# A change to a kernel

A Trainium2 kernel in raw Bass. Each change is traced through the code before it is run; then its result is given, and at the end why.

## The reference

~~~python
import numpy as np
import jax
import jax.numpy as jnp
def _softmax(x, axis=-1):
    return jax.nn.softmax(x, axis=axis)
def _gelu(x):
    return jax.nn.gelu(x, approximate=True)
def _silu(x):
    return jax.nn.silu(x)
def _sigmoid(x):
    return jax.nn.sigmoid(x)
def _layernorm(x, axis=-1, eps=1e-05):
    m = jnp.mean(x, axis=axis, keepdims=True)
    v = jnp.var(x, axis=axis, keepdims=True)
    return (x - m) / jnp.sqrt(v + eps)
def _scatter_add(tgt, idx, src, axis=0):
    return tgt.at[idx].add(src)
def _segment_sum(src, seg, n):
    return jax.ops.segment_sum(src, seg, n)
kernel_name = 'mk_gnn_resnorm_d2_gnn_r32_aef2bf'
def setup_inputs(seed: int=0):
    np.random.seed(seed)
    _w = jnp.asarray
    def _rec_inputs():
        import jax
        import jax.numpy as jnp
        _gk = jax.random.key(seed)
        x = -7.329e-05 + 0.9999 * jax.random.normal(jax.random.fold_in(_gk, 1), (50000, 256), jnp.float32)
        src = jax.random.randint(jax.random.fold_in(_gk, 2), (25000,), 0, 50000, jnp.int32)
        dst = jnp.minimum((50000 * jax.random.uniform(jax.random.fold_in(_gk, 3), (25000,)) ** 2.0).astype(jnp.int32), 49999)
        _o = jnp.argsort(dst, stable=True)
        src = src[_o]
        dst = dst[_o]
        edge_attr_64 = -9.77346e-05 + 0.999888 * jax.random.normal(jax.random.fold_in(_gk, 12), (25000, 64), jnp.float32)
        return (x, src, dst, edge_attr_64)
    x, src, dst, edge_attr_64 = _rec_inputs()
    def _L0_gnn_setup():
        import jax, jax.numpy as jnp
        import numpy as np
        DIM = 256
        HIDDEN = 256
        NUM_ENT = 6250
        NUM_TRI = 6250
        NUM_EDGES = 18750
        key = jax.random.key(seed)
        k1, k2, k3, k4, k5 = jax.random.split(key, 5)
        entity_emb = jax.random.normal(k1, (NUM_ENT, DIM), dtype=jnp.float32)
        src_idx = jax.random.randint(k2, (NUM_EDGES,), 0, NUM_ENT, dtype=jnp.int64)
        dst_idx = jax.random.randint(k3, (NUM_EDGES,), 0, NUM_TRI, dtype=jnp.int64)
        entity_triangle_index = jnp.stack([src_idx, dst_idx], axis=0)
        bound = 1.0 / np.sqrt(DIM)
        W = jax.random.uniform(k4, (HIDDEN, DIM), minval=-bound, maxval=bound, dtype=jnp.float32)
        b = jax.random.uniform(k5, (HIDDEN,), minval=-bound, maxval=bound, dtype=jnp.float32)
        return {'entity_emb': entity_emb, 'entity_triangle_index': entity_triangle_index, 'num_triangles': NUM_TRI, 'W': W, 'b': b}
    _L0_gnn_all = _L0_gnn_setup()
    _L0_gnn_in = {k: v for k, v in _L0_gnn_all.items() if k in ('W', 'b')}
    del _L0_gnn_all
    def _L1_gnn_setup():
        import jax, jax.numpy as jnp
        import numpy as np
        ALPHA = 0.2
        key = jax.random.key(seed)
        ks = jax.random.split(key, 6)
        N, E, F_IN, F_OUT, E_DIM = (50000, 25000, 256, 256, 64)
        h = jax.random.normal(ks[0], (N, F_IN), dtype=jnp.float32)
        e_feat = jax.random.normal(ks[1], (E, E_DIM), dtype=jnp.float32)
        W = jax.random.normal(ks[2], (F_OUT, F_IN), dtype=jnp.float32) * (1.0 / np.sqrt(F_IN))
        A = jax.random.normal(ks[3], (1, 2 * F_OUT + E_DIM), dtype=jnp.float32) * 0.05
        src = jax.random.randint(ks[4], (E,), 0, N, dtype=jnp.int32)
        dst = jax.random.randint(ks[5], (E,), 0, N, dtype=jnp.int32)
        return {'h': h, 'e_feat': e_feat, 'W': W, 'A': A, 'src': src, 'dst': dst}
    _L1_gnn_all = _L1_gnn_setup()
    _L1_gnn_in = {k: v for k, v in _L1_gnn_all.items() if k in ('W', 'A')}
    del _L1_gnn_all
    return {'x': x, 'src': src, 'dst': dst, 'edge_attr_64': edge_attr_64, 'L0_gnn_W': _L0_gnn_in['W'], 'L0_gnn_b': _L0_gnn_in['b'], 'L1_gnn_W': _L1_gnn_in['W'], 'L1_gnn_A': _L1_gnn_in['A']}
def reference(x, src, dst, edge_attr_64, L0_gnn_W, L0_gnn_b, L1_gnn_W, L1_gnn_A):
    import jax
    import jax.numpy as jnp
    def _L0_gnn_ref(entity_emb, entity_triangle_index, num_triangles, W, b):
        import jax, jax.numpy as jnp
        import numpy as np
        DIM = 256
        HIDDEN = 256
        NUM_ENT = 6250
        NUM_TRI = 6250
        NUM_EDGES = 18750
        src_idx = entity_triangle_index[0]
        dst_idx = entity_triangle_index[1]
        msgs = entity_emb[src_idx]
        agg = jax.ops.segment_sum(msgs, dst_idx, num_segments=num_triangles)
        counts = jax.ops.segment_sum(jnp.ones((src_idx.shape[0],), dtype=entity_emb.dtype), dst_idx, num_segments=num_triangles)
        agg = jnp.where(counts[:, None] > 0, agg / jnp.maximum(counts, 1.0)[:, None], agg)
        tri_out = jax.nn.relu(agg @ W.T + b)
        return tri_out
    def _L1_gnn_ref(h, e_feat, W, A, src, dst):
        import jax, jax.numpy as jnp
        import numpy as np
        ALPHA = 0.2
        N = h.shape[0]
        F_OUT = W.shape[0]
        z = h @ W.T
        z_src = z[src]
        z_dst = z[dst]
        a_src, a_dst, a_e = (A[0, :F_OUT], A[0, F_OUT:2 * F_OUT], A[0, 2 * F_OUT:])
        logits = z_src @ a_src + z_dst @ a_dst + e_feat @ a_e
        e = jax.nn.leaky_relu(logits, ALPHA)
        m = jax.ops.segment_max(e, dst, num_segments=N)
        ex = jnp.exp(e - m[dst])
        denom = jax.ops.segment_sum(ex, dst, num_segments=N)
        alpha = ex / denom[dst]
        h_out = jax.ops.segment_sum(alpha[:, None] * z_src, dst, num_segments=N)
        return h_out
    edge_index = jnp.stack([src, dst])
    x = _layernorm(x + _L0_gnn_ref(x, edge_index, 50000, L0_gnn_W, L0_gnn_b), axis=-1)
    x = _layernorm(x + _L1_gnn_ref(x, edge_attr_64, L1_gnn_W, L1_gnn_A, src, dst), axis=-1)
    return x
_drawn_inputs = setup_inputs
def setup_inputs(seed=0):
    import zlib
    import numpy as np
    out = dict(_drawn_inputs(seed))
    spreads = {}
    factors = {'L0_gnn_b': 2.703}
    for name, (base, spread) in spreads.items():
        noise = np.random.default_rng([zlib.crc32(name.encode()), seed]).standard_normal(out[name].shape)
        drawn = base * np.exp(spread * noise) if base else spread * noise
        out[name] = jnp.asarray(drawn.astype(out[name].dtype))
    for name, factor in factors.items():
        out[name] = (out[name] * factor).astype(out[name].dtype)
    return out
~~~

## The kernel

This version passes the check below. Parts that the changes do not touch are left out, as marked.

~~~python
from contextlib import ExitStack
import numpy as np
import concourse.bass as bass
from concourse import mybir
F32 = mybir.dt.float32
BF16 = mybir.dt.bfloat16
I32 = mybir.dt.int32
ALU = mybir.AluOpType
ACT = mybir.ActivationFunctionType
P = 128
N, D, E, DE = 50000, 256, 25000, 64
HALVES = D // P
GT = 7
TILES = 196
GROUPS = TILES // GT
GE = GT * P
EPAD = TILES * P
HT = TILES // 2
RB = 14
HB = RB // 2
BLOCK = P * RB
LAST_BLOCK = N - BLOCK
EPS = 1e-5
ALPHA = 0.2
BIG = 1e37
PAD_DST = 65535
FAR = 65536
CODE = P + 1
assert BLOCK * (GROUPS - 1) < N <= BLOCK * GROUPS and GROUPS % 2 == 0 and TILES == GROUPS * GT
DMA = 16
def gnn_kernel(nc, x, src_line, src_lane, dst_framed, dst_lane, dst_next_lane, code_step, attr_lane,
               w0_t, w1_t, w1, b0, att, out):
    table = nc.dram_tensor("row_table", (N + EPAD, D), F32).ap()
    by_edge = nc.dram_tensor("rows_by_edge", (GROUPS, P, GT * D), F32).ap()
    lead_line = nc.dram_tensor("lead_line", (EPAD,), F32).ap()
# ... lines 36 to 39 left out
    src_ordered = nc.dram_tensor("src_ordered", (EPAD, 1), I32).ap()
    dst_ordered = nc.dram_tensor("dst_ordered", (P + EPAD + 1,), I32).ap()
    dst_by_rank = nc.dram_tensor("dst_by_rank", (EPAD, 1), I32).ap()
    attr_ordered = nc.dram_tensor("attr_ordered", (EPAD, DE), F32).ap()
# ... lines 44 to 48 left out
    def block_of(blocks, whole, g, half):
        if isinstance(g, int) and g == GROUPS - 1:
            return whole[LAST_BLOCK:N, :].rearrange("(p r) d -> p (r d)", r=RB)[:, half * HB * D:(half + 1) * HB * D]
        return blocks[g][:, half * HB * D:(half + 1) * HB * D]
    def is_group(g):
        return not isinstance(g, int) or 0 <= g < GROUPS
    def wait(engine, semaphore, count):
        if not isinstance(count, int) or count > 0:
            engine.wait_ge(semaphore, count)
    def every_group(engine, turn, apart=2):
        for g in (0, 1):
            turn(g, g, 0)
        with engine.Fori(1, (GROUPS - apart) // 2) as i:
            for s in range(2):
                turn(2 * i + s, s, i)
        for g in range(GROUPS - apart, GROUPS):
            turn(g, g % 2, g // 2)
    ctx = ExitStack()
    with ctx:
        def sb(name, shape, dt=F32):
            return ctx.enter_context(nc.sbuf_tensor(name, shape, dt))
        def ps(name, shape, dt=F32):
            return ctx.enter_context(nc.psum_tensor(name, shape, dt))
        def sem(name):
            return ctx.enter_context(nc.semaphore(name))
        def pair(name):
            return [sem(f"{name}{s}") for s in range(2)]
# ... lines 76 to 129 left out
        XB = RB * D
        arena = sb("arena", [P, 6 * XB])
        x_in = arena[:, 0:2 * XB].rearrange("p (s r d) -> p s r d", s=2, r=RB)
        x_one = arena[:, 2 * XB:4 * XB].rearrange("p (s r d) -> p s r d", s=2, r=RB)
        x_two = arena[:, 4 * XB:6 * XB].rearrange("p (s r d) -> p s r d", s=2, r=RB)
        n_stats = sb("n_stats", [P, RB, 6])
        n_twice = sb("n_twice", [P, RB])
        n_gap = sb("n_gap", [P, RB])
        n_sq = sb("n_sq", [P, RB])
        n_part = sb("n_part", [P, RB])
        n_var = sb("n_var", [P, 2, RB])
        n_inv = sb("n_inv", [P, 2, RB])
        n_rstd = sb("n_rstd", [P, 2, RB])
        n_bias = sb("n_bias", [P, 2, RB])
        taken = [0]
        def view(parts, *shape):
            n = int(np.prod(shape))
            a = arena[0:parts, taken[0]:taken[0] + n]
            taken[0] += n
            if len(shape) == 2:
                a = a.rearrange("p (a b) -> p a b", a=shape[0])
            return a
        def rows(parts=HT):
            return view(parts, 2, P)
        a_dst, a_prev, a_next, a_up, a_up_next = (rows().bitcast(I32) for _ in range(5))
        ban_f, ban_r, nolead_f, nolead_r = rows(), rows(), rows(), rows()
        r_a, r_b, r_c, r_d, r_e, r_f = (rows() for _ in range(6))
        zeros_r, ones_r = rows(), rows()
        r_int, r_int2 = rows().bitcast(I32), rows().bitcast(I32)
        code_sb = view(HT, 2, 2)
        whole = view(1, 4, TILES)
        chain_row = view(1, TILES + 2)
        l_a, l_b = view(P, TILES), view(P, TILES)
        l_next, l_src = (view(P, TILES).bitcast(I32) for _ in range(2))
        w1_nat = view(P, HALVES, D)
        w1_sb = view(P, HALVES, D)
        dst_float = view(P, TILES)
        attr_sb = view(P, 2, GT * DE)
        att_wide = view(P, 4, P)
        finished = view(P, 2 * GT, D)
        LINE = HT * P
        half_line = arena[:, 0:LINE]
        half_out = arena[:, LINE:LINE + LINE // 2].bitcast(BF16)
        rank_f = arena[:, LINE + LINE // 2:LINE + LINE // 2 + 3 * TILES].rearrange("p (c t) -> p c t", c=3)
        rank_i = arena[:, LINE + LINE // 2 + 3 * TILES:LINE + LINE // 2 + 4 * TILES].bitcast(I32)
        attr_tile = dst_rows_sb[:, 0, 0, 0:DE]
        before_lane = dst_rows_sb[:, 0, 1, 0:P]
        ps_t = ps("ps_t", [P, 2, 512])
        ps_y = ps("ps_y", [P, 2, 512])
        ps_d = ps("ps_d", [P, 3, 512])
        ps_m = ps("ps_m", [P, 512])
        loaded = sem("loaded")
        consts_ready = sem("consts_ready")
        dve_step = sem("dve_step")
        wide_ready = sem("wide_ready")
        u_ready = sem("u_ready")
        tails_ready = sem("tails_ready")
        tails_row = sem("tails_row")
        chain_ready = sem("chain_ready")
        chain_cols = sem("chain_cols")
        flip_ready = sem("flip_ready")
        flipped = sem("flipped")
        exp_ready = sem("exp_ready")
        exp_done = sem("exp_done")
        disorder_counted = sem("disorder_counted")
        disorder_ready = sem("disorder_ready")
        half_loaded = sem("half_loaded")
        half_ranked = sem("half_ranked")
        rank_step = sem("rank_step")
        before_ready = sem("before_ready")
        ranked = sem("ranked")
        attr_tile_loaded = sem("attr_tile_loaded")
        pair_staged = sem("pair_staged")
        moved = sem("moved")
        framed = sem("framed")
        leads_ready = sem("leads_ready")
        leads_stored = sem("leads_stored")
        reloaded = sem("reloaded")
        setup_done = sem("setup_done")
        src_staged = sem("src_staged")
        gathers_open = sem("gathers_open")
        moves_open = sem("moves_open")
        x_loaded = pair("x_loaded")
        one_stored = pair("one_stored")
        two_stored = pair("two_stored")
        x_shifted, n_stat, n_aggr, n_vars = sem("x_shifted"), sem("n_stat"), sem("n_aggr"), sem("n_vars")
        n_inv_ready, n_rstd_ready, n_bias_ready = sem("n_inv_ready"), sem("n_rstd_ready"), sem("n_bias_ready")
        x_normed = sem("x_normed")
        search_ready, match_done = sem("search_ready"), sem("match_done")
        row_loaded = pair("row_loaded")
        row_kept = pair("row_kept")
        row_staged, row_dotted, logit_done = sem("row_staged"), sem("row_dotted"), sem("logit_done")
        row_turned = sem("row_turned")
        row_turn_copied = sem("row_turn_copied")
        row_projecting = sem("row_projecting")
        row_projected = sem("row_projected")
        attr_loaded = pair("attr_loaded")
        attr_scaled = sem("attr_scaled")
        class Layer:
            def __init__(self, tag):
                self.line_loaded = pair(tag + "_line_loaded")
                self.src_loaded = pair(tag + "_src_loaded")
                self.dst_loaded = pair(tag + "_dst_loaded")
                self.stored = pair(tag + "_stored")
                self.select_ready = sem(tag + "_select_ready")
                self.t_ready = sem(tag + "_t_ready")
                self.t_copied = sem(tag + "_t_copied")
                self.y_ready = sem(tag + "_y_ready")
                self.y_copied = sem(tag + "_y_copied")
                self.y_used = sem(tag + "_y_used")
                self.summed = sem(tag + "_summed")
                self.stat = sem(tag + "_stat")
                self.aggr = sem(tag + "_aggr")
                self.vars = sem(tag + "_vars")
                self.inv_ready = sem(tag + "_inv_ready")
                self.rstd_ready = sem(tag + "_rstd_ready")
                self.bias_ready = sem(tag + "_bias_ready")
                self.normed = sem(tag + "_normed")
                self.staged = sem(tag + "_staged")
        one, two = Layer("a"), Layer("b")
        block = ctx.enter_context(nc.Block())
        SETUP_LOADS = 16
        RELOADS = 10
        @block.sync
        def _(sp):
            def load(dst, src, done=loaded):
                sp.dma_start(dst, src, allow_slow_non_contiguous=True).then_inc(done, DMA)
            def rows_from(framed_line, at):
                return framed_line[at:at + EPAD].rearrange("(h t e) -> t h e", h=2, e=P)
            def load_rows(framed_line, done):
                for rows_sb, at in ((a_dst, P), (a_prev, P - 1), (a_next, P + 1), (a_up, 0), (a_up_next, 1)):
                    load(rows_sb, rows_from(framed_line, at), done)
            load_rows(dst_framed, loaded)
            for dst, src in (
                (w0_sb[:], w0_t.rearrange("(h p) n -> p h n", p=P)),
                (w1_nat, w1.rearrange("(h p) n -> p h n", p=P)),
                (b0_all[:], b0.partition_broadcast(P)),
                (att_cols[:], att[0:2 * D].rearrange("(c p) -> p c", p=P)),
                (att_edge[:], att[2 * D:2 * D + DE].partition_broadcast(P)),
                (src_idx[:], src_lane), (dst_l[:], dst_lane), (l_next, dst_next_lane), (code_sb, code_step),
                (src_ordered.rearrange("e o -> (e o)"), src_line), (dst_ordered, dst_framed),
            ):
                load(dst, src)
            sp.wait_ge(disorder_ready, 1)
            disorder = sp.value_load(disorder_sb[0:1, 0:1], min_val=0, max_val=EPAD)
            with sp.If(disorder > 0):
                sp.wait_ge(loaded, SETUP_LOADS * DMA)
                for h in range(2):
                    if h:
                        sp.wait_ge(half_ranked, h)
                    load(half_line.bitcast(I32), dst_framed[P + h * LINE:P + (h + 1) * LINE].partition_broadcast(P),
                         half_loaded)
                sp.wait_ge(before_ready, 2)
                load(attr_tile, attr_lane[:, 0, :], attr_tile_loaded)
                with sp.Fori(1, TILES) as t:
# ... lines 285 to 299 left out
            def load_line(ly, g, s, with_src):
                wait(sp, ly.y_ready, GT * (g - 1))
                sp.dma_start(carries[P - 1:P, s, :], lead_groups[g]).then_inc(ly.line_loaded[s], DMA)
                sp.dma_start(dst_line_sb[:, s, :], dst_groups[g].partition_broadcast(P)).then_inc(ly.line_loaded[s], DMA)
                if with_src:
                    sp.dma_start(src_line_sb[:, s, :], src_groups[g].partition_broadcast(HT)).then_inc(ly.line_loaded[s], DMA)
            def half_of(a, s, half):
                return a[:, s, half * HB:(half + 1) * HB].rearrange("p r d -> p (r d)")
            def load_x(g, s, half):
                sp.dma_start(half_of(x_in, s, half), block_of(x_blocks, x, g, half)).then_inc(x_loaded[s], DMA)
            def store_x(g, s, half):
                sp.wait_ge(x_normed, 2 * g + half + 1)
                sp.sem_inc(moves_open, 1)
                if isinstance(g, int) and g == GROUPS - 1 and half == 0:
                    sp.wait_ge(one_stored[1 - s], DMA * GROUPS)
                    sp.wait_ge(two_stored[1 - s], DMA * GROUPS)
                sp.dma_start(block_of(t_blocks, table[0:N, :], g, half), half_of(x_one, s, half)).then_inc(one_stored[s], DMA)
                sp.dma_start(block_of(o_blocks, out, g, half), half_of(x_two, s, half)).then_inc(two_stored[s], DMA)
            def store_rep(g, s):
                sp.wait_ge(one.normed, g + 1)
                sp.dma_start(rep_blocks[g], dst_rows_sb[:, s].rearrange("p k d -> p (k d)")).then_inc(one.stored[s], DMA)
# ... lines 321 to 334 left out
                load_x(s, s, 0)
            load_x(0, 0, 1)
            every_group(sp, move_one, 4)
            store_x(GROUPS - 1, 1, 1)
            store_rep(GROUPS - 1, 1)
            for s in range(2):
                sp.wait_ge(one_stored[s], DMA * GROUPS)
                sp.wait_ge(two_stored[s], DMA * GROUPS)
            sp.dma_start(w1_sb, w1_t.rearrange("(h p) n -> p h n", p=P)).then_inc(loaded, DMA)
            def attr_and_keep(ordered):
                def turn(g, s, it):
                    wait(sp, logit_done, g - 1)
                    if ordered:
                        sp.dma_start(attr_sb[:, s, :].rearrange("p (k f) -> p k f", k=GT),
                                     attr_ordered_groups[g]).then_inc(attr_loaded[s], DMA)
                    else:
                        sp.dma_start(attr_sb[:, s, :], attr_groups[g]).then_inc(attr_loaded[s], DMA)
                    keep(g - 1, 1 - s)
                return turn
            def keep(g, s):
                if is_group(g):
                    sp.wait_ge(row_projected, GT * (g + 1))
                    sp.dma_start(by_edge[g], proj[:, s * GT:(s + 1) * GT].rearrange("p k d -> p (k d)")).then_inc(row_kept[s], DMA)
            with sp.If(disorder > 0):
                every_group(sp, attr_and_keep(True))
            with sp.Else():
                every_group(sp, attr_and_keep(False))
            keep(GROUPS - 1, 1)
            def load_two(g, s, it):
                load_line(two, g, s, False)
                wait(sp, two.y_ready, GT * (g - 1))
                sp.dma_start(src_rows_sb[:, s].rearrange("p k d -> p (k d)"), by_edge[g]).then_inc(two.src_loaded[s], DMA)
                wait(sp, two.summed, g - 1)
                sp.dma_start(dst_rows_sb[:, s].rearrange("p k d -> p (k d)"), rep_blocks[g]).then_inc(two.dst_loaded[s], DMA)
            for s in range(2):
                sp.wait_ge(row_kept[s], DMA * GROUPS // 2)
                sp.wait_ge(one.stored[s], DMA * GROUPS // 2)
            sp.wait_ge(row_dotted, GROUPS)
            every_group(sp, load_two)
        @block.gpsimd
        def _(pool):
            nc.gpsimd.memset(ident[:], 0.0).then_inc(consts_ready, 1)
            nc.gpsimd.memset(dst_rows_sb[:], 0.0).then_inc(consts_ready, 1)
            nc.gpsimd.memset(zeros_r, 0.0).then_inc(consts_ready, 1)
            nc.gpsimd.memset(ones_r, 1.0).then_inc(consts_ready, 1)
            nc.gpsimd.iota(lane_code[:], [[GT, P]], base=1, channel_multiplier=0,
                           allow_small_or_imprecise_dtypes=True).then_inc(consts_ready, 1)
            pool.wait_ge(consts_ready, 5)
            nc.gpsimd.affine_select(out=ident[:], in_=ident[:], compare_op=ALU.not_equal, fill=1.0,
                                    base=0, pattern=[[-1, P]], channel_multiplier=1).then_inc(consts_ready, 1)
            nc.gpsimd.memset(carried[:], 0.0).then_inc(consts_ready, 1)
            nc.gpsimd.memset(carries[:], 0.0).then_inc(consts_ready, 1)
            pool.wait_ge(disorder_ready, 1)
            pool_disorder = pool.value_load(disorder_sb[0:1, 0:1], min_val=0, max_val=EPAD)
            with pool.If(pool_disorder > 0):
                pool.wait_ge(loaded, SETUP_LOADS * DMA)
                nc.gpsimd.memset(before_lane, 1.0).then_inc(before_ready, 1)
                pool.wait_ge(before_ready, 1)
                nc.gpsimd.affine_select(out=before_lane, in_=before_lane, compare_op=ALU.is_gt, fill=0.0,
                                        base=0, pattern=[[-1, P]], channel_multiplier=1).then_inc(before_ready, 1)
                pool.wait_ge(ranked, 1)
                pool.sem_inc(gathers_open, 1)
                with pool.Fori(1, TILES + 1) as n:
                    for c, what in enumerate((rank_i, src_idx, dst_l)):
                        nc.gpsimd.tensor_copy(tile_now[:, c:c + 1], what[:, bass.ds(n - 1, 1)]).then_inc(pair_staged, 1)
                    pool.wait_ge(pair_staged, 3 * n)
                    pool.sem_inc(gathers_open, 1)
                    pool.wait_ge(attr_tile_loaded, DMA * n)
                    pool.sem_inc(gathers_open, 1)
                    for into, rows_in in ((src_ordered, tile_now[:, 1:2]), (dst_by_rank, tile_now[:, 2:3]),
                                          (attr_ordered, attr_tile)):
                        pool.indirect_dma_start(
                            out=into, out_offset=bass.IndirectOffsetOnAxis(ap=tile_now[:, 0:1], axis=0),
                            in_=rows_in, in_offset=None, bounds_check=EPAD - 1, oob_is_err=False).then_inc(moved, DMA)
                    pool.wait_ge(moved, 3 * DMA * n)
                    pool.sem_inc(gathers_open, 1)
            pool.wait_ge(setup_done, 1)
            def gather(dst, src, idx, k, bound, done_sem):
                pool.indirect_dma_start(
                    out=dst, out_offset=None, in_=src,
                    in_offset=bass.IndirectOffsetOnAxis(ap=idx[:, k:k + 1], axis=0),
                    bounds_check=bound, oob_is_err=False).then_inc(done_sem, DMA)
            def gather_src(g, s, it):
                wait(pool, one.src_loaded[s], GT * DMA * it)
                nc.gpsimd.tensor_copy(idx_now[:, s, 0, :], src_idx[:, bass.ds(g * GT, GT)]).then_inc(src_staged, 1)
                wait(pool, one.t_ready, GT * (g - 1))
                pool.wait_ge(src_staged, g + 1)
                pool.sem_inc(gathers_open, 1)
                for k in range(GT):
                    gather(src_rows_sb[:, s, k, :], x, idx_now[:, s, 0], k, N - 1, one.src_loaded[s])
            def gather_dst(g, s, it):
                wait(pool, one.dst_loaded[s], GT * DMA * it)
                nc.gpsimd.tensor_copy(idx_now[:, s, 1, :], rep_idx[:, bass.ds(g * GT, GT)]).then_inc(one.staged, 1)
                wait(pool, one.stored[s], DMA * it)
                pool.wait_ge(one.staged, g + 1)
                pool.sem_inc(gathers_open, 1)
                for k in range(GT):
                    gather(dst_rows_sb[:, s, k, :], x, idx_now[:, s, 1], k, N - 1, one.dst_loaded[s])
            def gathers_one(g, s, it):
                if is_group(g + 1):
                    gather_src(g + 1, 1 - s, it + s)
                gather_dst(g, s, it)
            gather_src(0, 0, 0)
            every_group(pool, gathers_one)
            for s in range(2):
                pool.wait_ge(one_stored[s], DMA * GROUPS)
                pool.wait_ge(one.stored[s], DMA * GROUPS // 2)
            pool.wait_ge(match_done, GROUPS + 1)
            def gather_row(g, s, it):
                wait(pool, row_loaded[s], GT * DMA * it)
                nc.gpsimd.tensor_copy(idx_now[:, s, 0, :], row_idx[:, bass.ds(g * GT, GT)]).then_inc(row_staged, 1)
                pool.wait_ge(row_staged, g + 1)
                wait(pool, row_dotted, g - 1)
                pool.sem_inc(gathers_open, 1)
                for k in range(GT):
                    wait(pool, row_turned, GT * (g - 2) + k + 1)
                    pool.sem_inc(gathers_open, 1)
                    gather(src_rows_sb[:, s, k, :], table, idx_now[:, s, 0], k, N + EPAD - 1, row_loaded[s])
            pool.wait_ge(one.t_ready, TILES)
            for s in range(2):
                pool.wait_ge(one.src_loaded[s], GT * DMA * GROUPS // 2)
                pool.wait_ge(one.dst_loaded[s], GT * DMA * GROUPS // 2)
            every_group(pool, gather_row)
            for s in range(2):
                pool.wait_ge(two_stored[s], DMA * GROUPS)
                pool.wait_ge(row_loaded[s], GT * DMA * GROUPS // 2)
            def scatter(g, s, it):
                wait(pool, two.stored[s], GT * DMA * it)
                nc.gpsimd.tensor_copy(idx_now[:, s, 1, :], rep_idx[:, bass.ds(g * GT, GT)]).then_inc(two.staged, 1)
                pool.wait_ge(two.staged, g + 1)
                pool.wait_ge(two.normed, GT * (g + 1))
                pool.sem_inc(gathers_open, 1)
                for k in range(GT):
                    pool.indirect_dma_start(
                        out=out, out_offset=bass.IndirectOffsetOnAxis(ap=idx_now[:, s, 1, k:k + 1], axis=0),
                        in_=finished[:, s * GT + k, :], in_offset=None,
                        bounds_check=N - 1, oob_is_err=False).then_inc(two.stored[s], DMA)
            every_group(pool, scatter)
            for s in range(2):
                pool.wait_ge(two.stored[s], GT * DMA * GROUPS // 2)
        @block.tensor
        def _(pe):
            pe.wait_ge(disorder_counted, 1)
            nc.tensor.matmul(ps_m[0:1, 0:1], disorder_by[:], ones_sum[:], start=True, stop=True).then_inc(disorder_counted, 1)
            pe.wait_ge(wide_ready, 1)
            for j in range(2):
                for h in range(HALVES):
                    last = nc.tensor.matmul(ps_y[:, j, 0:D], att_wide[:, 2 * j + h, :], w1_nat[:, h, :],
                                            start=h == 0, stop=h == HALVES - 1)
            last.then_inc(u_ready, 1)
            def scan_turns(n, row, tail):
                pe.wait_ge(tails_ready, n + 1)
                for h in range(2):
# ... lines 488 to 495 left out
            def to_lanes(n, row):
                pe.wait_ge(flip_ready, n + 1)
                for h in range(2):
                    last = nc.tensor.transpose(ps_m[:, h * HT:(h + 1) * HT], row[:, h, :], ident[0:HT, 0:HT])
                last.then_inc(flipped, 1)
            def to_rows(n, lanes):
                pe.wait_ge(flip_ready, n + 1)
                for h in range(2):
                    last = nc.tensor.transpose(ps_m[0:HT, h * P:(h + 1) * P], lanes[:, h * HT:(h + 1) * HT], ident[:])
                last.then_inc(flipped, 1)
            def wholes_to_row(n):
                pe.wait_ge(flip_ready, n + 1)
                for j, (row, tail) in enumerate(((lead_f, P - 1), (lead_r, 0))):
                    for h in range(2):
                        last = nc.tensor.transpose(ps_m[0:1, j * TILES + h * HT:j * TILES + (h + 1) * HT],
                                                   row[:, h, tail:tail + 1], ident[0:HT, 0:HT])
                last.then_inc(flipped, 1)
# ... lines 513 to 524 left out
            def slot_of(s, k):
                return (GT * s + k) % 2
            def project(g, s, k, w, t_copied, y_copied, stop):
                slot = slot_of(s, k)
                pe.wait_ge(t_copied, GT * g + k + 1)
                wait(pe, y_copied, GT * g + k - 1)
                for h in range(HALVES):
                    last = nc.tensor.matmul(ps_y[:, slot, 0:D], sums_t[:, slot, h * P:(h + 1) * P], w[:, h, :],
                                            start=h == 0, stop=stop and h == HALVES - 1)
                return last
# ... lines 535 to 537 left out
                def sums(k):
                    wait(pe, one.t_copied, GT * g + k - 1)
                    for h in range(HALVES):
                        last = nc.tensor.matmul(ps_t[:, slot_of(s, k), h * P:(h + 1) * P],
                                                src_rows_sb[:, s, k, h * P:(h + 1) * P],
                                                same[:, s, k * P:(k + 1) * P], start=True, stop=True)
                    last.then_inc(one.t_ready, 1)
                def finish(k):
                    slot = slot_of(s, k)
                    project(g, s, k, w0_sb, one.t_copied, one.y_copied, False)
                    nc.tensor.matmul(ps_y[:, slot, 0:D], same[:, s, k * P:(k + 1) * P], b0_all[:], start=False, stop=False)
                    wait(pe, one.y_copied, GT * g + k)
                    nc.tensor.matmul(ps_y[:, slot, 0:D], carries[:, s, k * P:(k + 1) * P], carried[:, 1 - slot, :],
                                     start=False, stop=True).then_inc(one.y_ready, 1)
# ... lines 552 to 559 left out
                def turn(k):
                    wait(pe, row_turn_copied, GT * g + k - 1)
                    for h in range(HALVES):
                        last = nc.tensor.transpose(ps_t[:, slot_of(s, k), h * P:(h + 1) * P],
                                                   src_rows_sb[:, s, k, h * P:(h + 1) * P], ident[:])
                    last.then_inc(row_turned, 1)
                def finish(k):
                    project(g, s, k, w1_sb, row_turn_copied, row_projected, True).then_inc(row_projecting, 1)
# ... lines 568 to 602 left out
            def slot_of(s, k):
                return (GT * s + k) % 2
# ... lines 605 to 615 left out
            def node_rstd(g):
                wait(act, x_normed, 2 * g)
                act.wait_ge(n_inv_ready, g + 1)
                nc.scalar.activation(n_rstd[:], n_inv[:], ACT.Sqrt).then_inc(n_rstd_ready, 1)
# ... lines 620 to 630 left out
            def edge_rstd(ly, g, each):
                wait(act, ly.normed, each * g)
                act.wait_ge(ly.inv_ready, g + 1)
                nc.scalar.activation(e_rstd[:], e_inv[:], ACT.Sqrt).then_inc(ly.rstd_ready, 1)
            def edge_norm(g, s):
                act.wait_ge(one.bias_ready, g + 1)
                for k in range(GT):
                    last = nc.scalar.activation(dst_rows_sb[:, s, k, :], proj[:, GT * s + k, :], ACT.Identity,
                                                bias=e_bias[:, k:k + 1], scale=e_rstd[:, k:k + 1])
                last.then_inc(one.normed, 1)
# ... lines 641 to 673 left out
            def copy_two(g, s, k):
                wait(act, two.normed, GT * (g - 2) + k + 1)
                act.wait_ge(two.y_ready, GT * g + k + 1)
                last = nc.scalar.copy(proj[:, GT * s + k, :], ps_y[:, slot_of(s, k), 0:D])
                if k == GT - 1:
                    last = nc.scalar.copy(carried[:, 0, :], ps_y[:, slot_of(s, k), 0:D])
                last.then_inc(two.y_copied, 1)
            def norm_two(g, s, k):
                if k == 0:
                    act.wait_ge(two.bias_ready, g + 1)
                nc.scalar.activation(finished[:, s * GT + k, :], proj[:, GT * s + k, :], ACT.Identity,
                                     bias=e_bias[:, k:k + 1], scale=e_rstd[:, k:k + 1]).then_inc(two.normed, 1)
            def turn_two(g, s, it):
                for k in range(GT + 1):
                    if k < GT and is_group(g - 1):
                        norm_two(g - 1, 1 - s, k)
                    if k and is_group(g + 1):
                        copy_two(g + 1, 1 - s, k - 1)
                edge_rstd(two, g, GT)
                wait(act, two.stored[s], GT * DMA * it)
            for k in range(GT):
                copy_two(0, 0, k)
            every_group(act, turn_two)
            for k in range(GT):
                norm_two(GROUPS - 1, 1, k)
        @block.vector
        def _(dve):
            v = nc.vector
            steps = [0]
            def link(ins):
                steps[0] += 1
                ins.then_inc(dve_step, 1)
                dve.wait_ge(dve_step, steps[0])
            def link_all(instructions):
                for ins in instructions:
                    steps[0] += 1
                    ins.then_inc(dve_step, 1)
                dve.wait_ge(dve_step, steps[0])
            def seg_scan(n, vals, into, reverse, biggest):
                flags = (ban_r if reverse else ban_f) if biggest else (keep_r if reverse else keep_f)
                leads = (nolead_r if reverse else nolead_f) if biggest else (lead_r if reverse else lead_f)
                whole_row = whole[:, 2 * biggest + reverse, :]
                start = -BIG if biggest else 0.0
                op0, op1 = (ALU.add, ALU.max) if biggest else (ALU.mult, ALU.add)
                way = slice(None, None, -1) if reverse else slice(None)
                for h in range(2):
                    last = v.tensor_tensor_scan(into[:, h, way], flags[:, h, way], vals[:, h, way], start, op0, op1)
                last.then_inc(tails_ready, 1)
                row = chain_row[:, 0:TILES] if reverse else chain_row[:, 1:TILES + 1]
                link(v.memset(chain_row[:, TILES:TILES + 1] if reverse else chain_row[:, 0:1], start))
                dve.wait_ge(tails_row, n + 1)
                v.tensor_tensor_scan(row[:, way], whole_row[:, way], ps_m[0:1, 0:TILES][:, way], start,
                                     op0, op1).then_inc(chain_ready, 1)
                dve.wait_ge(chain_cols, n + 1)
                link_all(v.scalar_tensor_tensor(into[:, h, :], leads[:, h, :], ps_m[0:HT, 256 + h:257 + h],
                                                into[:, h, :], op0, op1) for h in range(2))
            def copy_wholes(n):
                dve.wait_ge(flipped, n + 1)
                for j in range(2):
                    v.tensor_copy(whole[:, j, :], ps_m[0:1, j * TILES:(j + 1) * TILES])
                link_all(v.tensor_scalar(whole[:, 2 + j, :], ps_m[0:1, j * TILES:(j + 1) * TILES], 1.0, BIG,
                                         ALU.subtract, ALU.mult) for j in range(2))
            def order_edges():
                own = rank_f[:, 2, :]
                dve.wait_ge(before_ready, 2)
                v.tensor_copy(dst_score[:], dst_l[:]).then_inc(rank_step, 1)
                for h in range(2):
                    dve.wait_ge(half_loaded, DMA * (h + 1))
                    base = 1 + h * (1 + TILES + HT)
                    v.tensor_copy(half_line, half_line.bitcast(I32)).then_inc(rank_step, 1)
                    dve.wait_ge(rank_step, base + 1)
                    def count(t, done):
                        v.tensor_scalar(half_out, half_line, dst_score[:, bass.ds(t, 1)], None, ALU.is_lt, ALU.add,
                                        accum_out=rank_f[:, h, bass.ds(t, 1)]).then_inc(rank_step, 1)
                        dve.wait_ge(rank_step, done)
                    def count_own(n, first, start):
                        count(first + n - 1, start + 2 * n - 1)
                        tile = half_line[:, bass.ds((n - 1) * P, P)]
                        v.scalar_tensor_tensor(half_out[:, 0:P], tile, dst_score[:, bass.ds(first + n - 1, 1)], before_lane,
                                               ALU.is_equal, ALU.mult, accum_out=own[:, bass.ds(first + n - 1, 1)])
                        v.tensor_scalar(tile, tile, -0.5, None, ALU.add).then_inc(rank_step, 1)
                        dve.wait_ge(rank_step, start + 2 * n)
                    if h == 0:
                        with dve.Fori(1, HT + 1) as n:
                            count_own(n, 0, base + 1)
                        with dve.Fori(1, HT + 1) as n:
                            count(HT + n - 1, base + 1 + 2 * HT + n)
                    else:
                        with dve.Fori(1, HT + 1) as n:
                            count(n - 1, base + 1 + n)
                        with dve.Fori(1, HT + 1) as n:
                            count_own(n, HT, base + 1 + HT)
                    v.memset(e_tmp[:], 0.0).then_inc(half_ranked, 1)
                last = 1 + 2 * (1 + TILES + HT)
                v.tensor_tensor(own, own, rank_f[:, 0, :], ALU.add).then_inc(rank_step, 1)
                dve.wait_ge(rank_step, last + 1)
                v.tensor_tensor(rank_i, own, rank_f[:, 1, :], ALU.add).then_inc(ranked, 1)
                dve.wait_ge(reloaded, RELOADS * DMA)
            dve.wait_ge(loaded, SETUP_LOADS * DMA)
            dve.wait_ge(consts_ready, 8)
            link(v.memset(ones_sum[:], 1.0))
            link(v.tensor_tensor(r_a, a_prev, a_dst, ALU.is_gt))
            v.tensor_reduce(disorder_by[:], r_a, axis=mybir.AxisListType.XY, op=ALU.add).then_inc(disorder_counted, 1)
            dve.wait_ge(disorder_counted, 2)
            v.tensor_copy(disorder_sb[:], ps_m[0:1, 0:1]).then_inc(disorder_ready, 1)
            dve.wait_ge(disorder_ready, 1)
            dve_disorder = dve.value_load(disorder_sb[0:1, 0:1], min_val=0, max_val=EPAD)
            with dve.If(dve_disorder > 0):
                order_edges()
            link_all((
                v.tensor_scalar(relu_b0[:], b0_all[:], 0.0, None, ALU.max),
                v.tensor_tensor(keep_f, a_dst, a_prev, ALU.is_equal),
                v.tensor_tensor(keep_r, a_dst, a_next, ALU.is_equal),
                v.tensor_tensor(rep_l[:], dst_l[:], l_next, ALU.not_equal),
                v.tensor_scalar(src_next1[:], src_idx[:], 1.0, None, ALU.add),
                v.tensor_copy(tile_first[:], a_dst[:, :, 0]),
                v.tensor_scalar(r_b, a_dst, 1.0, None, ALU.add),
                v.tensor_scalar(r_c, a_up, 1.0, None, ALU.add),
                v.tensor_tensor(r_d, a_dst, a_next, ALU.not_equal),
                v.tensor_tensor(r_e, a_up, a_up_next, ALU.not_equal),
            ))
            v.tensor_copy(att_wide, att_cols[:].unsqueeze(2).to_broadcast([P, 4, P])).then_inc(wide_ready, 1)
            link_all(v.tensor_tensor_scan(into[:, h, way], keep[:, h, way], zeros_r[:, h, :], 1.0, ALU.mult, ALU.add)
                     for into, keep, way in ((lead_f, keep_f, slice(None)), (lead_r, keep_r, slice(None, None, -1)))
                     for h in range(2))
            v.memset(l_b, 0.0).then_inc(leads_ready, 1)
            dve.wait_ge(leads_ready, 1)
            v.memset(l_b, 0.0).then_inc(flip_ready, 1)
            link_all((v.tensor_tensor(r_b, r_b, r_d, ALU.mult), v.tensor_tensor(r_c, r_c, r_e, ALU.mult)))
            link(v.tensor_tensor(r_b, r_b, r_c, ALU.subtract))
            link(v.tensor_copy(r_int, r_b))
            link(v.tensor_single_scalar(r_int2, r_int, 255, ALU.bitwise_and))
            link(v.tensor_copy(r_c, r_int2))
            link_all((
                v.tensor_tensor(step_hi[:, :, 0:P], r_b, r_c, ALU.subtract),
                v.tensor_copy(step_lo[:, :, 0:P], r_c),
                v.tensor_copy(step_hi[:, :, P], code_sb[:, :, 0]),
                v.tensor_copy(step_lo[:, :, P], code_sb[:, :, 1]),
                v.tensor_scalar(l_a, rep_l[:], -1.0, -float(FAR), ALU.add, ALU.mult),
            ))
            link(v.tensor_tensor(rep_idx[:], l_a, dst_l[:], ALU.add))
            copy_wholes(0)
            seg_scan(0, ones_r, r_a, 0, 0)
            v.tensor_copy(r_f, r_a).then_inc(flip_ready, 1)
            dve.wait_ge(flipped, 2)
            link(v.reciprocal(per_count[:], ps_m[:, 0:TILES]))
            dve.wait_ge(u_ready, 1)
            link_all((v.tensor_copy(u_src[:], ps_y[:, 0, 0:D]), v.tensor_copy(u_dst[:], ps_y[:, 1, 0:D])))
            v.reduce_sum(u_sum[:], u_dst[:], axis=mybir.AxisListType.X).then_inc(setup_done, 1)
            dve.wait_ge(setup_done, 1)
            def cols(a, g):
                return a[:, bass.ds(g * GT, GT)]
            def col(a, g, k):
                return a[:, bass.ds(g * GT + k, 1)]
            def selectors(g, s, it):
                dve.wait_ge(one.line_loaded[s], 3 * DMA * (it + 1))
                wait(dve, one.y_ready, GT * (g - 1))
                wait(dve, search_ready, g - 1)
                v.tensor_tensor(same[:, s, :].rearrange("p (k e) -> p k e", k=GT),
                                dst_line_sb[:, s, :].rearrange("p (k e) -> p k e", k=GT),
                                cols(dst_l, g).unsqueeze(2).to_broadcast([P, GT, P]), ALU.is_equal)
                for h in range(2):
                    last = v.tensor_scalar(below[:, h, s, :], src_line_sb[:, s, :], tile_first[:, h:h + 1], None, ALU.is_ge)
                last.then_inc(one.select_ready, 1)
            def aggregate(stats, twice, gap, sq, part, stat, aggr, g):
                dve.wait_ge(stat, g + 1)
                v.tensor_tensor(twice[:], stats[:, :, 1], stats[:, :, 4], ALU.add)
                v.tensor_tensor(sq[:], stats[:, :, 2], stats[:, :, 5], ALU.add)
                v.tensor_tensor(gap[:], stats[:, :, 1], stats[:, :, 4], ALU.subtract).then_inc(aggr, 1)
                dve.wait_ge(aggr, 3 * g + 1)
                v.scalar_tensor_tensor(gap[:], gap[:], 0.25, gap[:], ALU.mult, ALU.mult).then_inc(aggr, 1)
                dve.wait_ge(aggr, 3 * g + 2)
                v.scalar_tensor_tensor(part[:], sq[:], 1.0 / D, gap[:], ALU.mult, ALU.add).then_inc(aggr, 1)
                dve.wait_ge(aggr, 3 * g + 3)
            def node_stats(g, s, it):
# ... lines 849 to 860 left out
            def node_bias(g):
                dve.wait_ge(n_rstd_ready, g + 1)
                v.scalar_tensor_tensor(n_bias[:], n_twice[:].unsqueeze(1).to_broadcast([P, 2, RB]), -0.5, n_rstd[:],
                                       ALU.mult, ALU.mult).then_inc(n_bias_ready, 1)
            def finish_stats(ly, g, s):
                for k in range(GT):
                    last = v.bn_stats(e_stats[:, k, :], proj[:, s * GT + k, :])
                last.then_inc(ly.stat, 1)
                aggregate(e_stats, e_twice, e_gap, e_sq, e_part, ly.stat, ly.aggr, g)
                v.tensor_scalar(e_var[:], e_part[:], EPS, None, ALU.add).then_inc(ly.vars, 1)
                dve.wait_ge(ly.vars, g + 1)
                v.reciprocal(e_inv[:], e_var[:]).then_inc(ly.inv_ready, 1)
            def finish_bias(ly, g):
                dve.wait_ge(ly.rstd_ready, g + 1)
                v.scalar_tensor_tensor(e_bias[:], e_twice[:], -0.5, e_rstd[:], ALU.mult, ALU.mult).then_inc(ly.bias_ready, 1)
# ... lines 876 to 888 left out
            def score_one(g):
                dve.wait_ge(one.rstd_ready, g + 1)
                v.tensor_tensor(e_tmp[:], e_dot[:, 0, :], e_rstd[:], ALU.mult)
                finish_bias(one, g)
                dve.wait_ge(one.bias_ready, g + 1)
                v.scalar_tensor_tensor(cols(dst_score, g), e_bias[:], u_sum[:], e_tmp[:], ALU.mult, ALU.add)
# ... lines 895 to 928 left out
                dve.wait_ge(row_loaded[s], GT * DMA * (it + 1))
                for k in range(GT):
                    last = v.tensor_tensor_reduce(out=scrap[:, k, :], in0=src_rows_sb[:, s, k, :], in1=u_src[:], scale=1.0,
                                                  scalar=0.0, op0=ALU.mult, op1=ALU.add, accum_out=e_dot[:, s, k:k + 1])
                last.then_inc(row_dotted, 1)
                dve.wait_ge(row_dotted, g + 1)
                v.tensor_tensor(cols(logit_l, g), e_dot[:, s, :], e_tmp[:], ALU.add).then_inc(logit_done, 1)
            every_group(dve, dots)
            dve.wait_ge(logit_done, GROUPS)
            for s in range(2):
                dve.wait_ge(one_stored[s], DMA * GROUPS)
                dve.wait_ge(two_stored[s], DMA * GROUPS)
            link_all([v.tensor_scalar(ban, keep, 1.0, BIG, ALU.subtract, ALU.mult)
                      for ban, keep in ((ban_f, keep_f), (ban_r, keep_r), (nolead_f, lead_f), (nolead_r, lead_r))]
                     + [v.tensor_tensor(l_a, dst_score[:], rep_l[:], ALU.mult), v.tensor_copy(l_b, logit_l[:]),
                        v.tensor_copy(dst_float, dst_l[:])])
            v.memset(r_f, 0.0).then_inc(flip_ready, 1)
            copy_wholes(2)
            def rows_of_ps():
                return ps_m[0:HT, 0:2 * P].rearrange("p (h e) -> p h e", h=2)
            v.memset(r_c, 0.0).then_inc(flip_ready, 1)
            dve.wait_ge(flipped, 4)
            link(v.tensor_copy(r_a, rows_of_ps()))
            seg_scan(1, r_a, r_b, 1, 0)
            v.memset(r_d, 0.0).then_inc(flip_ready, 1)
            dve.wait_ge(flipped, 5)
            link(v.tensor_tensor(r_c, rows_of_ps(), r_b, ALU.add))
            link(v.scalar_tensor_tensor(r_c, r_c, ALPHA, r_c, ALU.mult, ALU.max))
            seg_scan(2, r_c, r_d, 0, 1)
            seg_scan(3, r_c, r_e, 1, 1)
            link(v.tensor_tensor(r_d, r_d, r_e, ALU.max))
            v.tensor_tensor(r_e, r_c, r_d, ALU.subtract).then_inc(exp_ready, 1)
            dve.wait_ge(exp_done, 1)
            seg_scan(4, r_e, r_f, 0, 0)
            v.tensor_copy(r_a, r_e).then_inc(flip_ready, 1)
            dve.wait_ge(flipped, 6)
            link(v.tensor_copy(weight_l[:], ps_m[:, 0:TILES]))
            v.tensor_copy(r_b, r_f).then_inc(flip_ready, 1)
            dve.wait_ge(flipped, 7)
            link(v.scalar_tensor_tensor(per_total[:], ps_m[:, 0:TILES], -1.0, rep_l[:], ALU.add, ALU.mult))
            link(v.tensor_scalar(per_total[:], per_total[:], 1.0, None, ALU.add))
            link(v.reciprocal(per_total[:], per_total[:]))
            def selectors_two(g, s, it):
                dve.wait_ge(two.line_loaded[s], 2 * DMA * (it + 1))
                wait(dve, two.y_ready, GT * (g - 1))
                for k in range(GT):
                    last = v.tensor_scalar(same[:, s, k * P:(k + 1) * P], dst_line_sb[:, s, k * P:(k + 1) * P],
                                           col(dst_float, g, k), col(weight_l, g, k), ALU.is_equal, ALU.mult)
                last.then_inc(two.select_ready, 1)
            def finish_two(g, s, it):
                dve.wait_ge(two.y_copied, GT * (g + 1))
                dve.wait_ge(two.dst_loaded[s], DMA * (it + 1))
                for k in range(GT):
                    row = proj[:, s * GT + k, :]
                    last = v.scalar_tensor_tensor(row, row, col(per_total, g, k), dst_rows_sb[:, s, k, :],
                                                  ALU.mult, ALU.add)
                last.then_inc(two.summed, 1)
                dve.wait_ge(two.summed, g + 1)
                finish_stats(two, g, s)
            def turn_two(g, s, it):
                if is_group(g + 1):
                    selectors_two(g + 1, 1 - s, it + s)
                if is_group(g - 1):
                    finish_bias(two, g - 1)
                finish_two(g, s, it)
            selectors_two(0, 0, 0)
            every_group(dve, turn_two)
            finish_bias(two, GROUPS - 1)
def kernel(x, src, dst, edge_attr_64, L0_gnn_W, L0_gnn_b, L1_gnn_W, L1_gnn_A):
    import concourse.bacc as bacc
    from concourse.bass_utils import run_bass_kernel_spmd
    def padded(a, before, after):
        return np.concatenate([np.asarray(before, np.int32),
                               np.asarray(a, np.int32), np.asarray(after, np.int32)])
    def lanes(line):
        return np.ascontiguousarray(line.reshape(TILES, P).T)
    src, dst = np.asarray(src), np.asarray(dst)
    src_line = padded(src, [], [0] * (EPAD - E))
    dst_line = padded(dst, [], [PAD_DST] * (EPAD - E))
    dst_framed = np.concatenate([np.full(P, -1, np.int32), dst_line, np.full(1, -1, np.int32)])
    code = N + np.arange(TILES) // GT * GE + np.arange(TILES) % GT
    step = np.diff(code, prepend=0)
    code_step = np.stack([step // 256 * 256, step % 256], -1).astype(np.float32).reshape(2, HT, 2).transpose(1, 0, 2)
    attr = np.concatenate([np.asarray(edge_attr_64), np.zeros((EPAD - E, DE), np.float32)])
    attr_lane = np.ascontiguousarray(attr.reshape(TILES, P, DE).transpose(1, 0, 2))
    w0, w1 = np.asarray(L0_gnn_W), np.asarray(L1_gnn_W)
    arrays = {
        "x": np.asarray(x), "src_line": src_line, "src_lane": lanes(src_line), "dst_framed": dst_framed,
        "dst_lane": lanes(dst_line), "dst_next_lane": lanes(dst_framed[P + 1:]),
        "code_step": np.ascontiguousarray(code_step), "attr_lane": attr_lane,
        "w0_t": np.ascontiguousarray(w0.T), "w1_t": np.ascontiguousarray(w1.T), "w1": w1,
        "b0": np.asarray(L0_gnn_b), "att": np.asarray(L1_gnn_A)[0],
    }
    nc = bacc.Bacc("TRN2", target_bir_lowering=False, num_devices=1)
    args = [nc.dram_tensor(name, a.shape, mybir.dt.from_np(a.dtype), kind="ExternalInput").ap()
            for name, a in arrays.items()]
    out = nc.dram_tensor("out", (N, D), F32, kind="ExternalOutput").ap()
    gnn_kernel(nc, *args, out)
    r = run_bass_kernel_spmd(nc, [arrays], core_ids=[0])
    return r.results[0]["out"]
~~~

## The check

Each version is built for the chip and then run in the instruction-level simulator with its race detector on. The run must end, and the outputs must be finite and agree with the reference within bounds. A version can fail by a data race, a semaphore race, a deadlock, NaN or inf, wrong values, a read of memory that it has not written, or a refusal by the build. The simulator fills memory that was never written with NaN and refuses most reads of bytes that still belong to an earlier tile.

## Change 1, to the kernel above

~~~diff
--- before.py
+++ after.py
@@ -205,6 +205,7 @@
         leads_ready = sem("leads_ready")
         leads_stored = sem("leads_stored")
         reloaded = sem("reloaded")
+        refilled = sem("refilled")
         setup_done = sem("setup_done")
         src_staged = sem("src_staged")
         gathers_open = sem("gathers_open")
@@ -408,6 +409,8 @@
                             in_=rows_in, in_offset=None, bounds_check=EPAD - 1, oob_is_err=False).then_inc(moved, DMA)
                     pool.wait_ge(moved, 3 * DMA * n)
                     pool.sem_inc(gathers_open, 1)
+                nc.gpsimd.memset(zeros_r, 0.0).then_inc(refilled, 1)
+                nc.gpsimd.memset(ones_r, 1.0).then_inc(refilled, 1)
             pool.wait_ge(setup_done, 1)
             def gather(dst, src, idx, k, bound, done_sem):
                 pool.indirect_dma_start(
@@ -769,6 +772,7 @@
                 dve.wait_ge(rank_step, last + 1)
                 v.tensor_tensor(rank_i, own, rank_f[:, 1, :], ALU.add).then_inc(ranked, 1)
                 dve.wait_ge(reloaded, RELOADS * DMA)
+                dve.wait_ge(refilled, 2)
             dve.wait_ge(loaded, SETUP_LOADS * DMA)
             dve.wait_ge(consts_ready, 8)
             link(v.memset(ones_sum[:], 1.0))
@@ -1002,7 +1006,7 @@
                                np.asarray(a, np.int32), np.asarray(after, np.int32)])
     def lanes(line):
         return np.ascontiguousarray(line.reshape(TILES, P).T)
-    src, dst = np.asarray(src), np.asarray(dst)
+    o = np.random.default_rng(5).permutation(E); src, dst = np.asarray(src)[o], np.asarray(dst)[o]; edge_attr_64 = np.asarray(edge_attr_64)[o]
     src_line = padded(src, [], [0] * (EPAD - E))
     dst_line = padded(dst, [], [PAD_DST] * (EPAD - E))
     dst_framed = np.concatenate([np.full(P, -1, np.int32), dst_line, np.full(1, -1, np.int32)])
~~~

### Trace

1. The hunks in order.
   - Hunk 1 adds semaphore `refilled`.
   - Hunk 2 adds two Pool memsets, on `zeros_r` and `ones_r`, inside `pool.If(pool_disorder > 0)` after the 196-trip loop. Each increments `refilled`.
   - Hunk 3 adds `dve.wait_ge(refilled, 2)` at the end of `order_edges`.
   - Hunk 4 permutes `src`, `dst` and `edge_attr_64` on the host with one permutation `o`.

2. Hunk 4: which path does it open? `v.tensor_tensor(r_a, a_prev, a_dst, ALU.is_gt)` counts descents. Sorted input gives 0, while a random permutation of 25000 edges gives thousands. So every `If(disorder > 0)` is taken. The same `o` orders all three arrays, so edges stay paired and the reference sums are unchanged up to rounding order.

3. Arena layout, in fp32 columns.
   - Five `a_*` rows take 0..1280, four ban/nolead rows reach 2304, and `r_a..r_f` reach 3840.
   - `zeros_r` is 3840..4096 and `ones_r` is 4096..4352.
   - `half_line` is 0..12544, `half_out` ends at 18816, `rank_f` at 19404 and `rank_i` at 19600, under 21504.

   So ranking overwrites both constants. The first memsets no longer hold when `seg_scan(0, ones_r, ...)` and the `lead_f` scan read them; the new memsets supply them.

4. Could the refill land while `half_line` is still in use? Pool passes `pool.wait_ge(ranked, 1)` before its loop. `ranked` is attached to the DVE add that writes `rank_i`, which is issued after `dve.wait_ge(rank_step, last + 1)`. The half loads finished before that, through `half_loaded` 16 and 32. No reader or writer of columns 3840..4352 remains, and `rank_i` lies elsewhere.

5. Rank counters by hand. The `dst_score` copy gives 1.
   - Half 0: the copy gives 2, 98 `count_own` trips give 198, and 98 counts give 296.
   - Half 1: base = 1 + 295 = 296. The copy gives 297, the counts reach 395, and `count_own` reaches 591.
   - `last` = 1 + 2·295 = 591, and the add makes 592.

   Trip n=1 of `count_own` at start 2 waits for 3 and then 4, as issued. Every wait is on the exact running total of one engine.

6. Are ranks unique? Tiles already passed hold value − 0.5, so `is_lt` counts their ties. The own tile adds equal lanes with j < p through `before_lane`, since p − j > 0 is kept. Later tiles count strictly smaller values only. The result is a stable permutation of 0..25087, with pads at 65535 last. The values are exact in fp32, and the scatter indices are unique and within `EPAD - 1`.

7. Pool loop. At n=1, `pair_staged` is 3, `attr_tile_loaded` 16 and `moved` 48. At n=98 they are 294, 1568 and 4704. At n=196 they are 588, 3136 and 9408. `tile_now` is rewritten only after the full `moved` count. The SP side of the loop and its reloads (lines 285 to 299) are left out and are not guessed at.

8. Do the reloads clash with the memsets? `RELOADS` = 10 matches five rows plus `src_idx`, `dst_l`, `l_next`, `code_sb` and `w1_nat`, but the lines are unseen. The printed views of those have columns 0..1280, 4864..4868, 6242..6438 and 6634..7146, disjoint from 3840..4352.

9. Hunk 3 and deadlock: Pool reaches the memsets through `ranked`, `attr_tile_loaded` and `moved`, none of which follows DVE's `refilled` wait. DVE issues `ranked` before waiting. Pool waits on `setup_done` only after the memsets, so there is no cycle. `refilled` has exactly two increments, both from Pool, and the wait asks for both. The Trainium skill's GPSIMD reference says consecutive Pool instructions are no barrier between cores; the two outputs are disjoint, and the full count covers both completions.

10. Operands: the memsets are fp32 SBUF on partitions 0..97, which Pool may write. The bytes are no larger than before. The total semaphore count cannot be formed, and one is added.

11. Other clobbered data: `att_wide`, `l_a`, `l_b` and `r_b` are computed after the branch. `dst_rows_sb` keeps `before_lane` and attribute values in places instead of zeros. These are finite, and rows with out-of-range `rep_idx` are not scattered to `out`. `dst_score` is rewritten by `score_one`. `link` is not called inside `order_edges`, so `steps` agrees on both paths.

12. Weighing: the riskiest new access is Pool's `memset(ones_r, 1.0)` over former `half_line` bytes. `pool.wait_ge(ranked, 1)` closes it below and `dve.wait_ge(refilled, 2)` above. The remaining risk sits in the unprinted SP lines that this input runs. The forecast is that the version passes.

Verdict before the run: it passes the check (chance of passing: 82 in 100).

### Result

The version passed the check.

## Why change 1 passed

A near version produced NaN or inf:

~~~text
NonfiniteError: ps_m has 89 nonfinite elements, 90.81632653061224%
~~~

From that version to this one:

~~~diff
--- before.py
+++ after.py
@@ -206,4 +206,5 @@
         leads_stored = sem("leads_stored")
         reloaded = sem("reloaded")
+        refilled = sem("refilled")
         setup_done = sem("setup_done")
         src_staged = sem("src_staged")
@@ -409,4 +410,6 @@
                     pool.wait_ge(moved, 3 * DMA * n)
                     pool.sem_inc(gathers_open, 1)
+                nc.gpsimd.memset(zeros_r, 0.0).then_inc(refilled, 1)
+                nc.gpsimd.memset(ones_r, 1.0).then_inc(refilled, 1)
             pool.wait_ge(setup_done, 1)
             def gather(dst, src, idx, k, bound, done_sem):
@@ -770,4 +773,5 @@
                 v.tensor_tensor(rank_i, own, rank_f[:, 1, :], ALU.add).then_inc(ranked, 1)
                 dve.wait_ge(reloaded, RELOADS * DMA)
+                dve.wait_ge(refilled, 2)
             dve.wait_ge(loaded, SETUP_LOADS * DMA)
             dve.wait_ge(consts_ready, 8)
~~~

Shuffled edges take the `disorder > 0` branch. There `half_line`, arena columns 0 to 12543, covers `zeros_r` (3840 to 4095) and `ones_r` (4096 to 4351), so the first memsets are lost. By the code, the new Pool memsets restore both. `pool.wait_ge(ranked, 1)` puts them after the last ranking use of those columns, and `dve.wait_ge(refilled, 2)` puts them before the scans that read them.

The near version lacks exactly these lines, and `zeros_r` and `ones_r` keep destination numbers less 0.5. The scan `v.tensor_tensor_scan(into[:, h, way], keep[:, h, way], zeros_r[:, h, :], 1.0, ALU.mult, ALU.add)` then gives lead flags that should be 0 or 1 but are in the thousands. `seg_scan(0, ones_r, r_a, 0, 0)` uses their tile tails as multipliers along the 196-tile chain, whose running value is multiplied by such a number at every tile, so it grows exponentially with the tile number and overflows fp32.

The message fits: 89 of 98 is 90.816 percent, and HT is 98. Likely one column of carries, `ps_m[0:HT, 256 + h:257 + h]`, has 9 finite entries before the overflow. The PE lines that fill it are left out and the message names no instruction, so the exact write is inferred.

On a chip. No chip run of this version is shown, and a pass in the simulator leaves that open.

The trace in hindsight. The forecast was right. Step 3 decided it: ranking "overwrites both constants" and "the new memsets supply them"; steps 4 and 9 close the order on both sides. The column bounds, the `rank_step` totals 296, 395, 591 and 592, and the loop counts 588, 3136 and 9408 recount correctly. Steps 7 and 8 rested on left-out SP lines for the tile loads and reloads; the pass settles that doubt for this one permutation in the simulator. The trace did not follow what stale constants would do, namely overflow in the tile chain; the near run supplies that.

To carry over. When an input opens a branch that reuses an arena as scratch, list the constants stored there before the branch and check that each is rewritten after the last scratch use and waited for before its next reader.
